# A change to a kernel

A Trainium2 kernel in raw Bass. Each change is traced through the code before it is run; then its result is given, and at the end why.

## The inputs

From the reference program:

~~~python
kernel_name = 'mk_flamingo_gated_d1_seqx_r4_fe80a8'
~~~

The reference program's inputs, by name, type and shape:

~~~text
x: float32 [32, 112, 256]
ctx_1024: float32 [32, 375, 256]
mask_BxS2_bk0: bool [32, 375]
g_xattn: float32 [1]
g_ffn: float32 [1]
L0_xattn_kv_gate: float32 []
L0_xattn_gamma_media: float32 [256]
L0_xattn_beta_media: float32 [256]
L0_xattn_gamma_lat: float32 [256]
L0_xattn_beta_lat: float32 [256]
L0_xattn_Wq: float32 [256, 512]
L0_xattn_Wk: float32 [256, 512]
L0_xattn_Wv: float32 [256, 512]
L0_xattn_Wout: float32 [512, 256]
L0_ffn_conf_w: float32 [8, 256]
L0_ffn_conf_b: float32 [8]
L0_ffn_gate_w: float32 [8, 1024, 256]
L0_ffn_up_w: float32 [8, 1024, 256]
L0_ffn_down_w: float32 [8, 256, 1024]
L0_ffn_wealth: float32 [8]
~~~

## The kernel

This version passes the check below. Parts that the changes do not touch are left out, as marked.

~~~python
from contextlib import ExitStack
import concourse.bass as bass
from concourse import mybir
F32 = mybir.dt.float32
F16 = mybir.dt.float16
BF16 = mybir.dt.bfloat16
I32 = mybir.dt.int32
U8 = mybir.dt.uint8
ALU = mybir.AluOpType
ACT = mybir.ActivationFunctionType
AX = mybir.AxisListType
P = 128
B, S, D = 32, 112, 256
SC = 375
CJ, CP = 3, 125
KD = D // P
H, DH = 8, 64
INNER = H * DH
MB = INNER // P
NK = SC + S + 1
QC = NK
TC = NK + S
KC = 4
KR = NK // KC
E, I = 8, 1024
IB = I // P
SCALE = DH ** -0.5
EPS = 1e-5
NEG = -1e30
PQ, PZ, PK, PV_, NPIECE = 0, 2, 4, 4 + MB, 4 + MB + KC
PRO = 2 + NPIECE
QB = MB // 2
SLOT_PIECES = {0: [PQ, PQ + 1], 2: [PK, PK + 1], 3: [PK + 2], 4: [PK + 3, PV_], 5: [PV_ + 1], 6: [PV_ + 2], 7: [PV_ + 3]}
SLOTS = 4
LN_MAX = D ** 0.5
TOP = 2.0 ** 14
P_TOP = 2.0 ** 12
TOK = B * S
PAIRS = B // 2
PADT = -(-(2 * S + P - 1) // P)
CAP = TOK + PADT * P - 2 * S
NT = (2 * TOK + E * (P - 1)) // P
XROWS = E * CAP + P
XW = D + 2
WCOL = 3 * KD * I
WG, WU, WD = 0, KD * I, 2 * KD * I
PIECES = 6
PCOL = WCOL // PIECES
AHEAD = 4
assert AHEAD * P * E <= 2 * (TOK - 8 * S)
RELOADS = 4
TURNED = (0, 1)
X_TOP = 2.0 ** 10
A_TOP = 2.0 ** -21
SPAN = 5
assert all(SPAN * p < -(-2 * (TOK - 8 * S) * p // (E * P)) for p in range(1, E))
ORDER = (0, 1, 2, 3, 4, 5, 6, 7)
QUADS = B // 4
RCHAIN = 20
QUAD_AT = {(1, 2): (1, 1, 0), (1, 4): (0, 1, 0), (1, 5): (0, 0, 2), (1, 6): (1, 0, 0), (1, 7): (1, 0, 0),
           (2, 2): (1, 1, 0), (2, 4): (0, 1, 0), (2, 5): (0, 0, 2), (2, 6): (1, 0, 0), (2, 7): (1, 0, 0),
           (3, 2): (1, 1, 0), (3, 4): (0, 1, 0), (3, 5): (0, 0, 2), (3, 6): (1, 0, 0)}
ECHAIN = 6
SPLIT_SQ = {(B - 1, h): (h,) for h in range(PIECES)}
SPLIT_AT = {(B - 1, 7): (0, 1), (B, 0): (2,), (B, 1): (3,), (B, 2): (4,), (B, 6): (5,)}
ORDER_AT = {2: (0, 1, 2), 4: (3, 4, 5), 5: (6, 7, 8), 6: (9, 10, 11)}
LAST_QUAD_AT = {(3, 2): (1, 1, 0), (3, 3): (2, 0, 0), (3, 4): (1, 1, 0)}
QUAD_STEPS = {1: 0, 2: 7, 3: 14}
PAIR_AT = {(B - 1, 5): (0, 1, 2, 3), (B - 1, 6): (4, 5, 6, 7, 8), (B - 1, 7): (9, 10, 11, 12, 13),
           (B, 3): (15, 16), (B, 4): (17, 18, 19),
           (B + 1, 2): (0, 1, 2, 3, 4), (B + 1, 3): (5, 6, 7, 8, 9), (B + 1, 4): (10, 11, 12, 13),
           (B + 1, 6): (15, 16), (B + 1, 7): (17, 18, 19)}
def build(nc, x, ctxt, mask, scal, lnw, wqkv, wout, confw, confbw, wffn, out):
    xs = nc.dram_tensor("routed_rows", (XROWS, XW), F32).ap()
    wsp = nc.dram_tensor("split_experts", (E - SLOTS, P, 2, WCOL), F16).ap()
    ctx = ExitStack()
    with ctx:
        def sem(name):
            return ctx.enter_context(nc.semaphore(name))
        def sb(name, shape, dt, stack=ctx):
            return stack.enter_context(nc.sbuf_tensor(name, shape, dt))
        def psum(name, shape, stack):
            return stack.enter_context(nc.psum_tensor(name, shape, F32))
        ident = sb("ident", [P, P], F32)
        scal_sb = sb("scal_sb", [P, 3], F32)
        gates = sb("gates", [P, 2], F32)
        minus_half = sb("minus_half", [P, 8], F32)
        counts = sb("counts", [1, E], F32)
        turn = sb("turn", [1, 64], F32)
        before = sb("before", [1, E, E], F32)
        nt_i = sb("nt_i", [1, E], I32)
        nt_f = sb("nt_f", [1, E], F32)
        nt_cum = sb("nt_cum", [1, E, E], F32)
        tile_end = sb("tile_end", [1, E], F32)
        tile_end_i = sb("tile_end_i", [1, E], I32)
        pad_row_i = sb("pad_row_i", [1, E], I32)
        past = sb("past", [1, 64, E], F32)
        jump = sb("jump", [1, E], F32)
        want = sb("want", [1, E], F32)
        key = sb("key", [1, E], F32)
        ahead = sb("ahead", [1, E, E], F32)
        rank = sb("rank", [1, E], F32)
        at_place = sb("at_place", [1, E, E], F32)
        placed = sb("placed", [1, E, E], F32)
        order_f = sb("order_f", [1, E], F32)
        order_i = sb("order_i", [1, E], I32)
        region = sb("region", [1, E + 1], F32)
        cnt_p = sb("cnt_p", [1, E], F32)
        past_jump = sb("past_jump", [1, 64, E], F32)
        t_exp = sb("t_exp", [1, 64], F32)
        t_row = sb("t_row", [1, 64], F32)
        t_exp_i = sb("t_exp_i", [1, 64], I32)
        t_row_i = sb("t_row_i", [1, 64], I32)
        reg_off = sb("reg_off", [1, E], F32)
        padrows = sb("padrows", [P, XW], F32)
        first_f = sb("first_f", [1, AHEAD], F32)
        first_i = sb("first_i", [1, AHEAD], I32)
        xt = [sb(f"xt{i}", [P, XW], F32) for i in range(AHEAD)]
        x1 = [sb(f"x1_{i}", [S, D], F32) for i in range(2)]
        filled = sb("filled", [S, E], F32)
        first_pref = sb("first_pref", [S, E], F32)
        tok_id = sb("tok_id", [S, 4], F32)
        zrow = sb("zrow", [S, 4, 2, XW], F32)
        lg = sb("lg", [S, 4, E], F32)
        ex = sb("ex", [S, 4, E], F32)
        bids = sb("bids", [S, 4, E], F32)
        tmp = sb("tmp", [S, 4, E], F32)
        top = sb("top", [S, 2, 4], F32)
        pick = sb("pick", [S, 4], F32)
        oh = sb("oh", [S, 2, 4, E], F32)
        both = sb("both", [S, 4, E], F16)
        gap = sb("gap", [S, 4], F32)
        gexp = sb("gexp", [S, 4], F32)
        w1 = sb("w1", [S, 4], F32)
        slot = sb("slot", [S, 4, E], F32)
        at_slot = sb("at_slot", [S, 2, 4, E], F32)
        slot_c = sb("slot_c", [S, 2, 4], F32)
        slot_i = sb("slot_i", [S, 2, 4], I32)
        ones = sb("ones", [P, P], F32)
        esq = sb("esq", [P, PIECES], F32)
        ebound = sb("ebound", [P, 3], F32)
        epow = sb("epow", [P, 3], F32)
# ... lines 143 to 261 left out
        s_xtp, s_xthi, s_xtlo, s_gu, s_silu, s_act = [sem(n) for n in (
            "s_xtp", "s_xthi", "s_xtlo", "s_gu", "s_silu", "s_act")]
        s_at, s_athi, s_atlo, s_down, s_yw, s_add = [sem(n) for n in (
            "s_at", "s_athi", "s_atlo", "s_down", "s_yw", "s_add")]
        def need(eng, semaphore, count):
            if not isinstance(count, int) or count > 0:
                eng.wait_ge(semaphore, count)
        def apart(eng):
            eng.sem_inc(s_carry, 1)
        def holds(b, lo, hi):
            return lo <= b <= hi if isinstance(b, int) else True
        def seq(b, n):
            if isinstance(b, int) and b > B - 3 and n >= PK:
                n -= KD
            return b * NPIECE + (PRO + n)
        def zseq(b, k):
            return k if isinstance(b, int) and b == 0 else seq(b - 2, PZ + k)
        def turned(t, i):
            return t * len(TURNED) + TURNED.index(i) + 1
        def in_place(p):
            return min(p, SLOTS)
        def constant(place, c):
            if isinstance(place, int):
                return consts[:, place, c:c + 1]
            return consts[:, bass.ds(place, 1), c:c + 1].rearrange("p e c -> p (e c)")
        def piece_cols(c):
            return slice(c * PCOL, (c + 1) * PCOL)
        block = ctx.enter_context(nc.Block())
        @block.sync
        def _(sp):
            def load_rows(b, p):
                need(sp, s_z, b - 1)
                need(sp, s_max, H * (b - 4) + 2)
                apart(sp)
                bb = bass.ds(b, 1)
                sp.dma_start(xc[p][:, :, :], ctxt[bb, :, :].rearrange("a (p j) d -> (a p) j d", j=CJ)).then_inc(s_xc[p], 16)
                sp.dma_start(xl[p][:, :], x[bb, :, :].rearrange("a s d -> (a s) d")).then_inc(s_xc[p], 16)
            def load_mask(b, p):
                need(sp, s_madd, b - 1)
                apart(sp)
                sp.dma_start(mraw[p][:, :], mask[bass.ds(b, 1), :].to_broadcast([S, SC])).then_inc(s_mask[p], 16)
            def load_residual(b, p):
                need(sp, s_x1, b - 1)
                apart(sp)
                sp.dma_start(xres[p][:, :], x[bass.ds(b, 1), :, :].rearrange("a s d -> (a s) d")).then_inc(s_xres[p], 16)
            def store_x1(b, p):
                sp.wait_ge(s_x1, b + 1)
                apart(sp)
                sp.dma_start(out[bass.ds(b * S, S), :], x1[p][:, :]).then_inc(s_x1st[p], 16)
# ... lines 311 to 319 left out
            def load_raw(p):
                e = sp.value_load(order_i[0:1, p:p + 1], min_val=0, max_val=E - 1)
                for c in range(PIECES):
                    need(sp, s_wlo, (p - 1) * PIECES + c + 1)
                    sp.dma_start(raw[:, piece_cols(c)],
                                 wffn[bass.ds(e, 1), :, piece_cols(c)].rearrange("a p c -> (a p) c")).then_inc(s_raw[c], 16)
# ... lines 326 to 337 left out
            def load_place(n):
                step_ = WCOL // RELOADS
                for c in range(RELOADS):
                    sp.dma_start(W2[:, n % SLOTS, :, c * step_:(c + 1) * step_],
                                 wsp[n - SLOTS, :, :, c * step_:(c + 1) * step_]).then_inc(s_there, 16)
                sp.wait_ge(s_there, 16 * RELOADS * (n + 1))
# ... lines 344 to 352 left out
            for n in range(SLOTS, E):
                last = sp.value_load(tile_end_i[0:1, n - SLOTS:n - SLOTS + 1], min_val=0, max_val=NT)
                sp.wait_ge(s_wput, 16 * (n - SLOTS + 1))
                sp.wait_ge(s_down, last + 1)
# ... lines 357 to 361 left out
        def _(pool):
# ... lines 363 to 387 left out
                def link(ins):
                    chain[0] += 1
                    ins.then_inc(s_rch, 1)
                    pool.wait_ge(s_rch, b * 7 + chain[0])
                    apart(pool)
# ... lines 393 to 404 left out
            def rows_lo(b, p):
                pool.wait_ge(s_zhi, b + 1)
                apart(pool)
                nc.gpsimd.tensor_tensor(zTs[p][:, 1, :, :], zT[:, :, :], zTs[p][:, 0, :, :], ALU.subtract).then_inc(s_zsplit, 1)
            def mask_bias(b, p):
                pool.wait_ge(s_mask[p], load_count(b, p, 16))
                need(pool, s_max, H * (b - 1))
                apart(pool)
                nc.gpsimd.tensor_scalar(madd[p][:, 0:SC].rearrange("q (j r) -> q j r", j=CJ),
                                        mraw[p][:, :].rearrange("q (r j) -> q j r", j=CJ),
                                        NEG, None, ALU.mult).then_inc(s_madd, 1)
            def rstd1(b):
                pool.wait_ge(s_mv1, b + 1)
                apart(pool)
                nc.gpsimd.tensor_scalar(rs1[:, 0:1], mv1[:, 1:2], EPS, None, ALU.add).then_inc(s_rch1, 1)
                pool.wait_ge(s_rch1, b + 1)
                apart(pool)
                nc.gpsimd.tensor_tensor(rs1[:, 1:2], rs1[:, 0:1], minus_half[0:S, 0:1], ALU.pow).then_inc(s_rs1, 1)
            def expert_pow(p):
                pool.wait_ge(s_ech, p * ECHAIN + 2)
                apart(pool)
                nc.gpsimd.tensor_tensor(epow[:, :], ebound[:, :], minus_half[:, 0:3], ALU.pow).then_inc(s_epow, 1)
            def load_raw(p, some):
                e = pool.value_load(order_i[0:1, p:p + 1], min_val=0, max_val=E - 1)
                for c in some:
                    pool.wait_ge(s_wlo, (p - 1) * PIECES + c + 1)
                    apart(pool)
                    pool.dma_start(raw[:, piece_cols(c)],
                                   wffn[bass.ds(e, 1), :, piece_cols(c)].rearrange("a p c -> (a p) c")).then_inc(s_rawp[c], 16)
            def scatter(n, half):
                pool.wait_ge(s_slots, n + 1)
                pool.wait_ge(s_zcopy, n * 4 + (half * 2 + 2))
                scatter_rows(half)
# ... lines 438 to 445 left out
            def scatter_rows(half):
                apart(pool)
                for g in (half * 2, half * 2 + 1):
                    for c in range(2):
                        pool.indirect_dma_start(xs[:, :], bass.IndirectOffsetOnAxis(ap=slot_i[:, c, g:g + 1], axis=0),
                                                zrow[:, g, c, :], None).then_inc(s_scat[half], 16)
            def load_count(b, p, step):
                return (b // 2 + 1) * step if isinstance(b, int) else (b - p) * (step // 2) + step
            def load_tile(t, k):
                early = isinstance(t, int) and t < AHEAD
                row = pool.value_load(first_i[0:1, t:t + 1] if early else t_row_i[0:1, t:t + 1] if isinstance(t, int) else t_row_i[0:1, bass.ds(t, 1)],
                                      min_val=0, max_val=E * CAP)
                pool.dma_start(xt[k][:, :], xs[bass.ds(row, P), :]).then_inc(s_xt[k], 16)
# ... lines 459 to 498 left out
            def add_tile(t, k):
                pool.wait_ge(s_yw, t + 1)
                apart(pool)
                pool.indirect_dma_start(out[:, :], bass.IndirectOffsetOnAxis(ap=xt[k][:, D:D + 1].bitcast(I32), axis=0),
                                        ysb[k % 2][:, :], None, compute_op=ALU.add).then_inc(s_add, 16)
            def step(t, k):
                if holds(t, 2, NT):
                    pool.wait_ge(s_add, t * 16 - 16)
                    apart(pool)
                if holds(t, AHEAD - 2, NT - 3):
                    load_tile(t + 2, (k + 2) % 4)
                p = t // SPAN + 1
                if p < E and t % SPAN == 3:
                    expert_pow(p)
                if holds(t, 1, NT):
                    add_tile(t - 1, (k - 1) % 4)
                if p < E - 1 and t % SPAN == 4:
# ... lines 516 to 524 left out
            for t in range(3):
                step(t, t % 4)
            for t in range(3, NT + 1):
                step(t, t % 4)
            pool.wait_ge(s_add, 16 * NT)
        @block.scalar
        def _(act):
# ... lines 532 to 549 left out
            def weights_hi(i):
                act.wait_ge(s_fit, 1)
                nc.scalar.activation(ws[:, 0, i, :], wr[:, i, :], ACT.Copy, scale=fit[:, i:i + 1]).then_inc(s_wsplit, 1)
            def norm_rows(b, p, part):
                if part == 0:
                    act.wait_ge(s_rstd, b + 1)
                    need(act, s_piece, 0 if isinstance(b, int) and b == 0 else zseq(b - 1, KD - 1) + 1)
                    for i in range(2):
                        nc.scalar.activation(z[0:CP, i, :], xc[p][:, i, :], ACT.Identity, bias=shift[0:CP, i:i + 1], scale=rs[0:CP, i:i + 1])
                else:
                    nc.scalar.activation(z[0:CP, 2, :], xc[p][:, 2, :], ACT.Identity, bias=shift[0:CP, 2:3], scale=rs[0:CP, 2:3])
                    nc.scalar.activation(z[0:S, 3, :], xl[p][:, :], ACT.Identity, bias=shift[0:S, 3:4], scale=rs[0:S, 3:4]).then_inc(s_z, 1)
# ... lines 562 to 569 left out
            def rows_hi(b, p):
                act.wait_ge(s_plo, zseq(b, KD - 1) + 1)
                nc.scalar.activation(zTs[p][:, 0, :, :], zT[:, :, :], ACT.Copy).then_inc(s_zhi, 1)
            def piece_hi(b, p, n):
# ... lines 574 to 577 left out
                elif n < PV_:
                    o, i = kT[p][:, 0, n - PK, :], src[:, 0:NK]
                else:
                    o, i = v[p][:, 0, n - PV_, :], src[0:KR, 0:INNER]
                nc.scalar.activation(o, i, ACT.Copy, scale=1.0 / TOP).then_inc(s_phi, 1)
            def exps(b, p, h):
                n = b * H + h
                act.wait_ge(s_max, n + 1)
                need(act, s_pt, n - 1)
                nc.scalar.activation(pr[h % 2][:, :], ms[h % 2][:, :], ACT.Exp, bias=nmax[p][:, h:h + 1], scale=-1.0,
                                     accum_out=rsum[p][:, h:h + 1]).then_inc(s_exp, 1)
            def probs_hi(b, h):
                n = b * H + h
                act.wait_ge(s_pt, n + 1)
                need(act, s_pv, n - 1)
                nc.scalar.activation(pT[h % 2][:, 0, :, 0:S], ptP[h % 2][0:KR, :, 0:S], ACT.Copy, scale=P_TOP).then_inc(s_pthi, 1)
            def heads_out_hi(b):
                act.wait_ge(s_aot, b + 1)
                nc.scalar.activation(aoT[:, 0, :, :], aoT_P, ACT.Copy, scale=1.0 / P_TOP).then_inc(s_aohi, 1)
            def norm2_out(b):
                act.wait_ge(s_z2t, b + 1)
                nc.scalar.activation(z2T[:, :, :], z2T_P, ACT.Copy).then_inc(s_z2c, 1)
            def copy_rows(b, g, n):
                act.wait_ge(s_z2, b + 1)
                need(act, s_scat[g // 2], n * 64)
                nc.scalar.activation(zrow[:, g, 0, 0:D], z2[g][:, :], ACT.Copy)
                nc.scalar.activation(zrow[:, g, 1, 0:D], z2[g][:, :], ACT.Copy).then_inc(s_zcopy, 1)
            def route_exps(rows, done):
                act.wait_ge(s_lg, done)
                nc.scalar.activation(ex[:, rows, :], lg[:, rows, :], ACT.Exp, scale=-1.0).then_inc(s_rexp, 1)
            def route_gap(rows, n):
                act.wait_ge(s_oh, n + 1)
                nc.scalar.activation(gexp[:, rows], gap[:, rows], ACT.Exp).then_inc(s_gexp, 1)
# ... lines 611 to 635 left out
                        copy_rows(b - 4, g, q - 1)
                    if h == 1 and g == 1 and routing:
                        route_exps(slice(0, 4), q * 4)
                    if h == 1 and g == 3 and routing:
                        route_gap(slice(0, 4), q - 1)
                    if isinstance(b, int) and (b, h) in SPLIT_SQ:
                        for c in SPLIT_SQ[(b, h)]:
                            expert_squares(0, c)
                    if isinstance(b, int) and (b, h) in SPLIT_AT:
                        for c in SPLIT_AT[(b, h)]:
                            expert_hi(0, c)
                    if isinstance(b, int) and b >= B - 1:
                        if (b, h) == (B - 1, 3):
                            route_exps(slice(0, 2), B - 2)
                        if (b, h) == (B, 1):
                            route_gap(slice(0, 2), QUADS - 1)
                            copy_rows(B - 4, 0, QUADS - 1)
                            copy_rows(B - 3, 1, QUADS - 1)
                        if (b, h) == (B, 5):
                            copy_rows(B - 2, 2, QUADS - 1)
                        if (b, h) == (B + 1, 1):
                            route_exps(slice(2, 4), B)
                            copy_rows(B - 1, 3, QUADS - 1)
                        if (b, h) == (B + 1, 5):
                            route_gap(slice(2, 4), QUADS)
            def expert_squares(p, c):
                if p < 2:
                    act.wait_ge(s_raw[c], 16 * (p + 1))
                else:
                    act.wait_ge(s_rawp[c], 16 * (p - 1))
                need(act, s_esq, p * PIECES + c)
                if c == 0:
                    need(act, s_bnd, p)
                nc.scalar.activation(junk[:, :], raw[:, piece_cols(c)], ACT.Square, accum_out=esq[:, c:c + 1]).then_inc(s_esq, 1)
            def expert_hi(p, c):
                if c == 0:
                    act.wait_ge(s_esc, p + 1)
                    if p == 0:
                        act.wait_ge(s_pv, H * (B - 1))
                    if p > SLOTS:
                        act.wait_ge(s_wput, 16 * (p - SLOTS))
                nc.scalar.activation(W2[:, in_place(p), 0, piece_cols(c)], raw[:, piece_cols(c)], ACT.Copy,
                                     scale=escale[:, c // 2:c // 2 + 1]).then_inc(s_whi, 1)
            def put_place(p):
                act.wait_ge(s_wlo, (p + 1) * PIECES)
                act.dma_start(wsp[p - SLOTS, :, :, :], W2[:, SLOTS, :, :]).then_inc(s_wput, 16)
            for part in range(2):
                norm_rows(0, 0, part)
            weights_hi(0)
            rows_out(0)
            weights_hi(1)
            rows_hi(0, 0)
            for i in range(2, 4):
                weights_hi(i)
            for part in range(2):
                norm_rows(1, 1, part)
            for n in range(NPIECE):
                if n == PZ:
                    rows_out(1)
                    rows_hi(1, 1)
                elif n != PZ + 1:
                    piece_hi(0, 0, n)
            for part in range(2):
                norm_rows(2, 0, part)
            for b in range(B + 2):
                body(b, b % 4, b // 4)
            def place_of(t):
                return 0 if t < 3 else act.value_load(t_exp_i[0:1, t:t + 1], min_val=0, max_val=E - 1)
            def tile_hi(t, q):
                act.wait_ge(s_xtp, t + 1)
                nc.scalar.activation(xT[q][:, 0, :, :], xP, ACT.Copy, scale=X_TOP).then_inc(s_xthi, 1)
            def silu(t, i, place):
                act.wait_ge(s_gu, t * 2 + (i + 1))
                need(act, s_act, (t - 1) * 2 + (i + 1))
                nc.scalar.activation(sg[i][:, :], gP[i][:, :], ACT.Silu, scale=constant(place, 0)).then_inc(s_silu, 1)
            def act_hi(t, q, i):
                if i in TURNED:
                    act.wait_ge(s_at, turned(t, i))
                else:
                    act.wait_ge(s_act, t * 2 + (i + 1))
                need(act, s_down, t)
                src = aP if i in TURNED else act_h[i]
                nc.scalar.activation(aT[q][i][:, 0, :, :].rearrange("p m s -> p (m s)"), src[:, :], ACT.Copy).then_inc(s_athi, 1)
            def step(t, k):
                q = k % 2
                if t < NT:
                    if t == 3:
                        act.wait_ge(s_tab, 1)
                    place = place_of(t)
                    silu(t, 0, place)
                    if 0 not in TURNED:
                        act_hi(t, q, 0)
                if t > 0:
                    act_hi(t - 1, 1 - q, 1)
                if t < NT - 1:
                    tile_hi(t + 1, 1 - q)
                if t < NT:
                    silu(t, 1, place)
                    if 0 in TURNED:
                        act_hi(t, q, 0)
                p, j = t // SPAN + 1, t % SPAN
                if p < E:
                    if j < 3:
                        for c in (2 * j, 2 * j + 1):
                            expert_squares(p, c)
                    else:
                        for c in range((j - 3) * 3, (j - 2) * 3):
                            expert_hi(p, c)
                if SLOTS < p <= E and j == 0:
                    put_place(p - 1)
            tile_hi(0, 0)
            for t in range(NT + 1):
                step(t, t % 4)
        @block.vector
        def _(dve):
            dve.wait_ge(s_ident, 4)
            nc.vector.tensor_copy(turn[:, :], iot[0:1, :])
            nc.vector.tensor_tensor(before[:, :, :], iot2[:, 1, :, :], iot2[:, 0, :, :], ALU.is_le)
            nc.vector.tensor_scalar(reg_off[:, :], iot[0:1, 0:E], float(CAP), None, ALU.mult)
            for g in range(4):
                nc.vector.tensor_scalar(tok_id[:, g:g + 1], iot[0:S, 0:1], float(g * S), None, ALU.add)
            nc.vector.tensor_scalar(padrows[:, D:D + 1].bitcast(I32), iot[:, 0:1], float(TOK), None, ALU.add).then_inc(s_dconst, 1)
            for e in range(E):
                nc.vector.memset(filled[:, e:e + 1], float(e * CAP))
                nc.vector.memset(first_pref[:, e:e + 1], float(E - e))
                nc.vector.memset(want[:, e:e + 1], float(ORDER[e] + 1))
            nc.vector.memset(region[:, E:E + 1], float(E * CAP))
            def load_count(b, p, step):
                return (b // 2 + 1) * step if isinstance(b, int) else (b - p) * (step // 2) + step
            def norm_stats(b, p):
                dve.wait_ge(s_xc[p], load_count(b, p, 32))
                for i in range(CJ):
                    nc.vector.bn_stats(bn[0:CP, i, :], xc[p][:, i, :])
                nc.vector.bn_stats(bn[0:S, 3, :], xl[p][:, :]).then_inc(s_bn, 1)
                dve.wait_ge(s_bn, b + 1)
                need(dve, s_rstd, b)
                apart(dve)
                for i in range(CJ):
                    nc.vector.bn_aggr(mv[0:CP, i, :], bn[0:CP, i, :])
                nc.vector.bn_aggr(mv[0:S, 3, :], bn[0:S, 3, :]).then_inc(s_mv, 1)
            def latents_out(b):
                need(dve, s_zsplit, b)
                for k in range(KD):
                    dve.wait_ge(s_phi, zseq(b, k) + 1)
                    src = fP[k][:, SC:SC + S]
                    nc.vector.tensor_scalar(zT[:, k, SC:SC + S], src, lnkv[:, 0, k:k + 1], lnkv[:, 1, k:k + 1], ALU.mult, ALU.add)
                    nc.vector.tensor_scalar(zT[:, k, QC:QC + S], src, lnv[:, 2, k:k + 1], lnv[:, 3, k:k + 1], ALU.mult, ALU.add).then_inc(s_plo, 1)
            def piece_lo(b, p, n):
                dve.wait_ge(s_phi, seq(b - 1, n) + 1)
                src = fP[n % 2]
                if n < PZ:
                    half = slice(n * QB, (n + 1) * QB)
                    o, hi, i = qT[p][:, 1, half, 0:S], qT[p][:, 0, half, 0:S], src[:, 0:QB * S].rearrange("p (m s) -> p m s", m=QB)
                elif n < PV_:
                    o, hi, i = kT[p][:, 1, n - PK, :], kT[p][:, 0, n - PK, :], src[:, 0:NK]
                else:
                    o, hi, i = v[p][:, 1, n - PV_, :], v[p][:, 0, n - PV_, :], src[0:KR, 0:INNER]
                nc.vector.scalar_tensor_tensor(out=o, in0=i, scalar=1.0 / TOP, in1=hi, op0=ALU.mult, op1=ALU.subtract).then_inc(s_plo, 1)
            def masked_max(b, p, h):
                n = b * H + h
                dve.wait_ge(s_sim, n + 1)
                need(dve, s_exp, n - 1)
                if h == 0:
                    dve.wait_ge(s_madd, b + 1)
                apart(dve)
                nc.vector.tensor_tensor_reduce(out=ms[h % 2][:, :], in0=simP[h % 2][0:S, 0:NK], in1=madd[p][:, :], scale=sim_undo[0:S, 0:1],
                                               scalar=3.0e38, op0=ALU.add, op1=ALU.min, accum_out=nmax[p][:, h:h + 1]).then_inc(s_max, 1)
            def probs_lo(b, h):
                n = b * H + h
                dve.wait_ge(s_pthi, n + 1)
                nc.vector.scalar_tensor_tensor(out=pT[h % 2][:, 1, :, 0:S], in0=ptP[h % 2][0:KR, :, 0:S], scalar=P_TOP,
                                               in1=pT[h % 2][:, 0, :, 0:S], op0=ALU.mult, op1=ALU.subtract).then_inc(s_ptlo, 1)
            def sums_inverse(b, p):
                dve.wait_ge(s_exp, b * H + H)
                nc.vector.reciprocal(rinv[:, :], rsum[p][:, :]).then_inc(s_rinv, 1)
            def heads_out(b, p):
                dve.wait_ge(s_pv, b * H + H)
                dve.wait_ge(s_rinv, b + 1)
                need(dve, s_aot, b)
                nc.vector.tensor_tensor(ao[:, :].rearrange("p (h d) -> p h d", h=H), oP[0:S, :].rearrange("p (h d) -> p h d", h=H),
                                        rinv[:, :].unsqueeze(2).to_broadcast([S, H, DH]), ALU.mult).then_inc(s_ao, 1)
            def heads_out_lo(b):
                dve.wait_ge(s_aohi, b + 1)
                nc.vector.scalar_tensor_tensor(out=aoT[:, 1, :, :], in0=aoT_P, scalar=1.0 / P_TOP, in1=aoT[:, 0, :, :],
                                               op0=ALU.mult, op1=ALU.subtract).then_inc(s_aolo, 1)
            def residual(b, p):
                dve.wait_ge(s_y, b + 1)
                dve.wait_ge(s_xres[p], load_count(b, p, 16))
# ... lines 824 to 832 left out
            def norm2(b, g):
                p = g % 2
                dve.wait_ge(s_rs1, b + 1)
                need(dve, s_zcopy, b - 3)
                nc.vector.tensor_scalar(z2[g][:, :], x1[p][:, :], mv1[:, 0:1], rs1[:, 1:2], ALU.subtract, ALU.mult).then_inc(s_z2, 1)
            def per_expert(ap, rows):
                return ap.unsqueeze(1).to_broadcast([S, rows.stop - rows.start, E])
            def per_batch(ap, rows):
                return ap.unsqueeze(2).to_broadcast([S, rows.stop - rows.start, E])
            chain = [0]
            def after_last(n):
                need(dve, s_route, n * RCHAIN + chain[0])
            def link(ins):
                chain[0] += 1
                ins.then_inc(s_route, 1)
            def route(n, rows, step):
# ... lines 849 to 852 left out
                elif step < 17:
                    weigh_choice(n, rows, step)
                else:
                    place(n, rows, step)
            def choose(n, rows, step):
# ... lines 858 to 862 left out
                after_last(n)
                c, m = (0, step - 3) if step < 8 else (1, step - 9)
                if step == 1:
                    link(nc.vector.reciprocal(bids[:, rows, :], tmp[:, rows, :]))
# ... lines 867 to 877 left out
                elif m == 3:
                    link(nc.vector.tensor_reduce(pick[:, rows], tmp[:, rows, :], AX.X, ALU.max))
                else:
                    link(nc.vector.tensor_tensor(oh[:, c, rows, :], per_expert(first_pref[:, :], rows), per_batch(pick[:, rows], rows), ALU.is_equal))
                if step == 13:
# ... lines 883 to 885 left out
            def route_rank(n, rows):
                dve.wait_ge(s_rank, n + 1)
                link(nc.vector.tensor_tensor(slot[:, rows, :], rank_P[:, rows, :], per_expert(filled[:, :], rows), ALU.add))
                after_last(n)
                link(nc.vector.tensor_tensor(filled[:, :], filled[:, :], tot_P, ALU.add))
            def weigh_choice(n, rows, step):
                if step == 15:
                    dve.wait_ge(s_gexp, n + 1)
                    link(nc.vector.tensor_scalar(w1[:, rows], gexp[:, rows], 1.0, None, ALU.add))
                else:
                    after_last(n)
                    link(nc.vector.reciprocal(w1[:, rows], w1[:, rows]))
            def place(n, rows, step):
                after_last(n)
                width = rows.stop - rows.start
                if step == 17:
                    for half in range(2):
                        if rows.start <= half * 2 < rows.stop:
                            need(dve, s_scat[half], (QUADS - 1 if rows.stop - rows.start == 2 else n) * 64)
                    nc.vector.tensor_scalar(zrow[:, rows, 0, D + 1:D + 2], w1[:, rows].unsqueeze(2), gates[0:S, 1:2], None, ALU.mult)
                    nc.vector.scalar_tensor_tensor(out=zrow[:, rows, 1, D + 1:D + 2], in0=w1[:, rows].unsqueeze(2), scalar=gates[0:S, 1:2],
# ... lines 907 to 911 left out
                elif step == 18:
# ... lines 913 to 915 left out
                    assert chain[0] == RCHAIN, chain[0]
                else:
                    nc.vector.tensor_copy(slot_i[:, :, rows], slot_c[:, :, rows]).then_inc(s_slots, 1)
            def over(ap):
                return ap.unsqueeze(1).to_broadcast([1, E, E])
            def count_rows():
                tlink(nc.vector.tensor_tensor(counts[:, :], filled[0:1, :], reg_off[:, :], ALU.subtract))
            def order_experts(step):
# ... lines 924 to 945 left out
                elif step == 10:
                    tlink(nc.vector.tensor_scalar(first_f[:, :], turn[:, 0:AHEAD], float(P), region[:, 0:1], ALU.mult, ALU.add))
                else:
                    nc.vector.tensor_copy(first_i[:, :], first_f[:, :]).then_inc(s_order, 1)
            def pad_rows():
                nc.vector.tensor_copy(pad_row_i[:, :], filled[0:1, :]).then_inc(s_padr, 1)
            tchain = [0]
            def tlink(ins):
                tchain[0] += 1
                ins.then_inc(s_tabch, 1)
                dve.wait_ge(s_tabch, tchain[0])
            def elink(p, n, ins):
                ins.then_inc(s_ech, 1)
                dve.wait_ge(s_ech, p * ECHAIN + n)
            def expert_bound(p, sums):
                dve.wait_ge(s_bnd, p + 1)
                elink(p, 1, nc.vector.tensor_reduce(ebound[:, :], sums[:, 0:PIECES].rearrange("p (m c) -> p m c", c=2), AX.X, ALU.add))
                elink(p, 2, nc.vector.tensor_scalar(ebound[:, :], ebound[:, :], 1e-18, None, ALU.max))
# ... lines 964 to 973 left out
            def expert_lo(p, c):
                dve.wait_ge(s_whi, p * PIECES + c + 1)
                nc.vector.scalar_tensor_tensor(out=W2[:, in_place(p), 1, piece_cols(c)], in0=raw[:, piece_cols(c)],
                                               scalar=escale[:, c // 2:c // 2 + 1], in1=W2[:, in_place(p), 0, piece_cols(c)],
                                               op0=ALU.mult, op1=ALU.subtract).then_inc(s_wlo, 1)
            todo = [0]
            def body(b, g, q):
# ... lines 981 to 984 left out
                for h in range(H):
                    def route_some(point):
                        at = LAST_QUAD_AT if b == B - 1 else QUAD_AT
                        if routing and (g, h) in at:
                            for _ in range(at[(g, h)][point]):
                                route(q - 1, slice(0, 4), todo[0])
                                todo[0] += 1
# ... lines 992 to 1000 left out
                    if holds(b, 0, B - 2):
                        for n in SLOT_PIECES.get(h, []):
                            piece_lo(b + 1, 1 - p, n)
                            if n == SLOT_PIECES[h][0]:
                                route_some(1)
                    else:
                        route_some(1)
                    if h == 4 and holds(b, 1, B):
# ... lines 1009 to 1011 left out
                    route_some(2)
                    if h == 2 and holds(b, 1, B):
                        heads_out(b - 1, 1 - p)
                    if isinstance(b, int) and (b, h) == (B, 3):
                        route_rank(QUADS - 1, slice(0, 2))
                        need(dve, s_route, (QUADS - 1) * RCHAIN + chain[0])
                        pad_rows()
                    if isinstance(b, int) and (b, h) == (B + 1, 5):
                        route_rank(QUADS, slice(2, 4))
                    if isinstance(b, int) and (b, h) in PAIR_AT:
                        for step in PAIR_AT[(b, h)]:
                            route(QUADS - 1 + (b == B + 1), slice(2, 4) if b == B + 1 else slice(0, 2), step)
                    if h < 2 and holds(b, 1, B):
                        probs_lo(b - 1, H - 2 + h)
                    if h >= 2 and holds(b, 0, B - 1):
                        probs_lo(b, h - 2)
                    if isinstance(b, int) and b == B - 4 and h in ORDER_AT:
                        for step in ORDER_AT[h]:
                            order_experts(step)
                    if isinstance(b, int) and (b, h) == (B - 1, 6):
                        expert_bound(0, fP[0])
                    if isinstance(b, int) and (b, h) == (B - 1, 7):
                        expert_scale(0)
                    if isinstance(b, int) and (b, h) in SPLIT_AT:
                        for c in SPLIT_AT[(b, h)]:
                            expert_lo(0, c)
                    if h == 5 and holds(b, 1, B):
                        residual(b - 1, 1 - p)
                    if holds(b, 0, B - 4):
                        if h == 3:
                            norm_stats(b + 3, 1 - p)
            def logits(b, g):
                dve.wait_ge(s_logit, b + 1)
                nc.vector.tensor_tensor(lg[:, g, :], lg_P, confb[:, 0, :], ALU.add).then_inc(s_lg, 1)
            dve.wait_ge(s_cld, 64)
            nc.vector.tensor_scalar(lnkv[:, :, :], lnv[:, 2:4, :], scal_sb[:, 2:3], None, ALU.mult).then_inc(s_lnkv, 1)
            norm_stats(0, 0)
            dve.wait_ge(s_mv, 1)
            norm_stats(1, 1)
            def slink(n, ins):
                ins.then_inc(s_sch, 1)
                dve.wait_ge(s_sch, n)
            def weights_lo(i):
                dve.wait_ge(s_wsplit, i + 1)
                return nc.vector.scalar_tensor_tensor(out=ws[:, 1, i, :], in0=wr[:, i, :], scalar=fit[:, i:i + 1], in1=ws[:, 0, i, :],
                                                      op0=ALU.mult, op1=ALU.subtract)
            dve.wait_ge(s_bound, 1)
            slink(1, nc.vector.tensor_reduce(bound[:, 4:5], simP[0][:, 4:8], AX.X, ALU.add))
            slink(2, nc.vector.tensor_scalar(bound[:, 4:5], bound[:, 4:5], 2.0, 1e-30, ALU.mult, ALU.max))
            slink(3, nc.vector.tensor_scalar(bound[:, 0:4], simP[0][:, 0:4], 1e-30, None, ALU.max))
            dve.wait_ge(s_small, 1)
            slink(4, nc.vector.tensor_scalar(small[:, :].bitcast(I32), small[:, :].bitcast(I32), 0x7F800000, None, ALU.bitwise_and))
            nc.vector.tensor_scalar(fit[:, :], small[:, :], TOP, None, ALU.mult).then_inc(s_fit, 1)
            dve.wait_ge(s_fit, 1)
            nc.vector.tensor_scalar(lnkv[:, :, :], lnkv[:, :, :], fit[:, 4:5], None, ALU.mult)
            nc.vector.tensor_scalar(lnv[:, :, :], lnv[:, :, :], fit[:, 4:5], None, ALU.mult).then_inc(s_fit, 1)
            slink(5, nc.vector.tensor_scalar(held[:, :], fit[:, 0:3], small[:, 4:5], None, ALU.mult))
            nc.vector.tensor_tensor(twice[:, 0:1], held[:, 0:1], held[:, 1:2], ALU.mult)
            slink(6, nc.vector.tensor_tensor(twice[:, 1:2], held[:, 2:3], fit[:, 3:4], ALU.mult))
            slink(7, nc.vector.reciprocal(undo[:, :], twice[:, :]))
            nc.vector.tensor_scalar(sim_undo[:, :], undo[:, 0:1], -SCALE, None, ALU.mult)
            dve.wait_ge(s_gate, 1)
            nc.vector.tensor_scalar(gates[:, 0:1], gates[:, 0:1], undo[:, 1:2], None, ALU.mult).then_inc(s_fit, 1)
            weights_lo(0)
            dve.wait_ge(s_fit, 3)
            latents_out(0)
            weights_lo(1).then_inc(s_wready, 1)
            weights_lo(2)
            weights_lo(3).then_inc(s_wready, 1)
            norm_stats(2, 0)
            dve.wait_ge(s_const, 1)
            nc.vector.tensor_copy(earlier_h[:, :], earlier[:, :])
            nc.vector.memset(ones_h[:, :], 1.0)
            for n in range(NPIECE):
                if n == PZ:
                    latents_out(1)
                elif n != PZ + 1:
                    piece_lo(0, 0, n)
            for b in range(B + 2):
                body(b, b % 4, b // 4)
            def place_of(t):
                return 0 if t < 3 else dve.value_load(t_exp_i[0:1, t:t + 1], min_val=0, max_val=E - 1)
            def tile_lo(t, q):
                dve.wait_ge(s_xthi, t + 1)
                nc.vector.scalar_tensor_tensor(out=xT[q][:, 1, :, :], in0=xP, scalar=X_TOP, in1=xT[q][:, 0, :, :],
                                               op0=ALU.mult, op1=ALU.subtract).then_inc(s_xtlo, 1)
            def gated(t, i, place):
                dve.wait_ge(s_silu, t * 2 + (i + 1))
                if i in TURNED:
                    need(dve, s_at, turned(t - 1, i))
                nc.vector.scalar_tensor_tensor(out=act_h[i][:, :], in0=uP[i][:, :], scalar=constant(place, 2), in1=sg[i][:, :],
                                               op0=ALU.mult, op1=ALU.mult).then_inc(s_act, 1)
            def act_lo(t, q, i):
                dve.wait_ge(s_athi, t * 2 + (i + 1))
                src = aP if i in TURNED else act_h[i]
                nc.vector.tensor_tensor(aT[q][i][:, 1, :, :].rearrange("p m s -> p (m s)"), src[:, :],
                                        aT[q][i][:, 0, :, :].rearrange("p m s -> p (m s)"), ALU.subtract).then_inc(s_atlo, 1)
            def weigh(t, k, place):
                dve.wait_ge(s_down, t + 2)
                need(dve, s_add, (t - 1) * 16)
                nc.vector.tensor_scalar(ysb[k % 2][:, :], yP, xt[k][:, D + 1:D + 2], constant(place, 1), ALU.mult, ALU.mult).then_inc(s_yw, 1)
            def step(t, k, place, last_place):
                q = k % 2
                p, j = t // SPAN + 1, t % SPAN
                if t < NT:
                    gated(t, 0, place)
                    if 0 not in TURNED:
                        act_lo(t, q, 0)
                if t > 0:
                    act_lo(t - 1, 1 - q, 1)
                if t < NT - 1:
                    tile_lo(t + 1, 1 - q)
                if p < E and j == 3:
                    expert_bound(p, bP)
                if t < NT:
                    gated(t, 1, place)
                    if 0 in TURNED:
                        act_lo(t, q, 0)
                if p < E and j == 3:
                    expert_scale(p)
                if t > 0:
                    weigh(t - 1, (k - 1) % 4, last_place)
                if p < E and j >= 3:
                    for c in range((j - 3) * 3, (j - 2) * 3):
                        expert_lo(p, c)
            def tile_table():
                count_rows()
                tlink(nc.vector.tensor_tensor(placed[:, :, :], at_place[:, :, :], over(counts[0:1, :]), ALU.mult))
                tlink(nc.vector.tensor_reduce(cnt_p[:, :], placed[:, :, :], AX.X, ALU.add))
                tlink(nc.vector.tensor_scalar(nt_i[:, :], cnt_p[:, :], float(P - 1), None, ALU.add))
                tlink(nc.vector.tensor_scalar(nt_i[:, :], nt_i[:, :], P.bit_length() - 1, None, ALU.arith_shift_right))
                tlink(nc.vector.tensor_copy(nt_f[:, :], nt_i[:, :]))
                tlink(nc.vector.tensor_tensor(nt_cum[:, :, :], before[:, :, :], over(nt_f[:, :]), ALU.mult))
                tlink(nc.vector.tensor_reduce(tile_end[:, :], nt_cum[:, :, :], AX.X, ALU.add))
                tlink(nc.vector.tensor_copy(tile_end_i[:, :], tile_end[:, :]))
                tlink(nc.vector.tensor_tensor(past[:, :, :], turn[:, :].unsqueeze(2).to_broadcast([1, 64, E]),
                                              tile_end[:, :].unsqueeze(1).to_broadcast([1, 64, E]), ALU.is_ge))
                tlink(nc.vector.tensor_reduce(t_exp[:, :], past[:, :, :], AX.X, ALU.add))
                tlink(nc.vector.tensor_scalar(t_exp_i[:, :], t_exp[:, :], float(E - 1), None, ALU.min))
                tlink(nc.vector.tensor_tensor(jump[:, :], region[:, 1:E + 1], region[:, 0:E], ALU.subtract))
                tlink(nc.vector.scalar_tensor_tensor(out=jump[:, :], in0=nt_f[:, :], scalar=-float(P), in1=jump[:, :], op0=ALU.mult, op1=ALU.add))
                tlink(nc.vector.tensor_tensor(past_jump[:, :, :], past[:, :, :], jump[:, :].unsqueeze(1).to_broadcast([1, 64, E]), ALU.mult))
                tlink(nc.vector.tensor_reduce(t_row[:, :], past_jump[:, :, :], AX.X, ALU.add))
                tlink(nc.vector.scalar_tensor_tensor(out=t_row[:, :], in0=turn[:, :], scalar=float(P), in1=t_row[:, :], op0=ALU.mult, op1=ALU.add))
                tlink(nc.vector.tensor_scalar(t_row[:, :], t_row[:, :], region[:, 0:1], None, ALU.add))
                nc.vector.tensor_scalar(t_row_i[:, :], t_row[:, :], float(E * CAP), None, ALU.min).then_inc(s_tab, 1)
            tile_lo(0, 0)
            place = None
            for t in range(NT + 1):
                last_place, place = place, None if t == NT else place_of(t)
                step(t, t % 4, place, last_place)
                if t == 0:
                    tile_table()
        @block.tensor
        def _(pe):
            PARTS = [(0, 0), (0, 1), (1, 0)]
            def product(o, lhs, rhs, blocks):
                todo = [(k, a, c) for k in range(blocks) for a, c in PARTS]
                for n, (k, a, c) in enumerate(todo):
                    last = nc.tensor.matmul(o, lhs(k, a), rhs(k, c), start=n == 0, stop=n == len(todo) - 1)
                return last
            def weight(i):
                return ws[:, :, i, :].rearrange("p h (k c) -> p h k c", k=KD)
            def bank_free(number):
                need(pe, s_phi, number - 1)
                need(pe, s_plo, number - 1)
            def rows_T(b):
                pe.wait_ge(s_z, b + 1)
                for k in range(KD):
                    bank_free(zseq(b, k))
                    for i in range(CJ):
                        nc.tensor.transpose(fP[k][:, i * CP:(i + 1) * CP], z[0:CP, i, k * P:(k + 1) * P], ident[0:CP, 0:CP])
                    nc.tensor.transpose(fP[k][:, SC:SC + S], z[0:S, 3, k * P:(k + 1) * P], ident[0:S, 0:S]).then_inc(s_piece, 1)
            def piece(b, p, n):
                if n == PQ:
                    pe.wait_ge(s_zsplit, b + 1)
                bank_free(seq(b - 1, n))
                o = fP[n % 2]
                if n < PZ:
                    for m in range(QB):
                        c = (n * QB + m) * P
                        last = product(o[:, m * S:(m + 1) * S], lambda k, a: weight(0)[:, a, k, c:c + P],
                                       lambda k, a: zTs[p][:, a, k, QC:QC + S], KD)
                elif n < PV_:
                    m = n - PK
                    last = product(o[:, 0:NK], lambda k, a: weight(1)[:, a, k, m * P:(m + 1) * P],
                                   lambda k, a: zTs[p][:, a, k, 0:NK], KD)
                else:
                    c = n - PV_
                    last = product(o[:, 0:INNER], lambda k, a: zTs[p][:, a, k, c * KR:c * KR + P],
                                   lambda k, a: weight(2)[:, a, k, :], KD)
                last.then_inc(s_piece, 1)
            def sims(b, p, h):
                n = b * H + h
                pe.wait_ge(s_plo, seq(b - 1, PK + h // 2) + 1)
                need(pe, s_max, n)
                for t, (a, c) in enumerate(PARTS):
                    for i in range(2):
                        r = slice(i * DH, (i + 1) * DH)
                        last = nc.tensor.matmul(simP[i][:, 0:NK], qT[p][r, a, h // 2, :], kT[p][r, c, h // 2, :],
                                                start=t == 0, stop=t == len(PARTS) - 1)
                        if t == len(PARTS) - 1:
                            last.then_inc(s_sim, 1)
            def probs_T(b, h):
                n = b * H + h
                pe.wait_ge(s_exp, n + 1)
                need(pe, s_ptlo, n - 1)
                for c in range(KC):
                    last = nc.tensor.transpose(ptP[h % 2][0:KR, c, 0:S], pr[h % 2][:, c * KR:(c + 1) * KR], ident[0:S, 0:S])
                last.then_inc(s_pt, 1)
# ... lines 1222 to 1229 left out
            def heads_T(b):
                pe.wait_ge(s_ao, b + 1)
                need(pe, s_z2c, b)
                for m in range(MB):
                    last = nc.tensor.transpose(aoT_P[:, m, :], ao[:, m * P:(m + 1) * P], ident[0:S, 0:S])
                last.then_inc(s_aot, 1)
            def out_proj(b):
                pe.wait_ge(s_aolo, b + 1)
                wo = ws[:, :, 3, :].rearrange("p h (m d) -> p h m d", m=MB)
                product(y_P, lambda k, a: aoT[:, a, k, :], lambda k, a: wo[:, a, k, :], MB).then_inc(s_y, 1)
            def norm2_T(b, g):
                pe.wait_ge(s_z2, b + 1)
                for k in range(KD):
                    last = nc.tensor.transpose(z2T_P[:, k, :], z2[g][:, k * P:(k + 1) * P], ident[0:S, 0:S])
                last.then_inc(s_z2t, 1)
            def confidences(b):
                pe.wait_ge(s_z2c, b + 1)
                need(pe, s_lg, b)
                for k in range(KD):
                    last = nc.tensor.matmul(lg_P, z2T[:, k, :], confT[:, k, :], start=k == 0, stop=k == KD - 1)
                last.then_inc(s_logit, 1)
# ... lines 1251 to 1259 left out
            def expert_sums(p, sums):
                pe.wait_ge(s_esq, (p + 1) * PIECES)
                need(pe, s_ech, p * ECHAIN)
                nc.tensor.matmul(sums[:, 0:PIECES], ones[:, :], esq[:, :], start=True, stop=True).then_inc(s_bnd, 1)
# ... lines 1264 to 1313 left out
            def tile_T(t, k):
                pe.wait_ge(s_xt[k], t // 4 * 16 + 16 if isinstance(t, int) else (t - k) * 4 + 16)
                need(pe, s_xtlo, t)
                for i in range(KD):
                    last = nc.tensor.transpose(xP[:, i, :], xt[k][:, i * P:(i + 1) * P], ident[:, :])
                last.then_inc(s_xtp, 1)
            W2_bytes = W2[:, :, :, :].rearrange("p s h c -> p (s h c)").bitcast(U8)
            def weights_of(byte, a, off, n):
                return W2_bytes[:, bass.ds(byte + (a * WCOL + off) * 2, n * 2)].bitcast(F16)
            def byte_of(place):
                return place % SLOTS * (2 * WCOL * 2)
            def gate_up(t, q, i, slot_):
# ... lines 1326 to 1328 left out
                for o, w in ((gP[i], WG), (uP[i], WU)):
                    if i in TURNED:
                        col = w + i * 512
                        last = product(o[:, :], lambda k, a: xT[q][:, a, k, :],
# ... lines 1333 to 1339 left out
            def act_T(t, i):
                pe.wait_ge(s_act, t * 2 + (i + 1))
                need(pe, s_atlo, t * 2 + i)
                for m in range(IB // 2):
                    last = nc.tensor.transpose(aP[:, m * P:(m + 1) * P], act_h[i][:, m * P:(m + 1) * P], ident[:, :])
                last.then_inc(s_at, 1)
            def down(t, q, slot_):
                pe.wait_ge(s_atlo, t * 2 + 2)
                need(pe, s_yw, t)
                product(yP, lambda k, a: aT[q][k // 4][:, a, k % 4, :],
                        lambda k, a: weights_of(slot_, a, WD + k * D, D), IB).then_inc(s_down, 1)
            def place_of(t):
                return 0 if t < 3 else pe.value_load(t_exp_i[0:1, t:t + 1], min_val=0, max_val=E - 1)
            def weights_there(place):
                pe.wait_ge(s_wlo, place * PIECES + PIECES)
                pe.wait_ge(s_there, place * (16 * RELOADS) + 16 * RELOADS)
            def step(t, k, byte, last_byte):
                q = k % 2
                if t < NT:
                    gate_up(t, q, 0, byte)
                if t > 0:
                    act_T(t - 1, 1)
                if t < NT - 1:
                    tile_T(t + 1, (k + 1) % 4)
                if t // SPAN + 1 < E and t % SPAN == 3:
                    expert_sums(t // SPAN + 1, bP)
                if t < NT:
                    gate_up(t, q, 1, byte)
                place = next_byte = None
                if t == 2:
                    pe.wait_ge(s_tab, 1)
                if t < NT - 1:
                    place = place_of(t + 1)
                    next_byte = byte_of(place)
                if t < NT and 0 in TURNED:
                    act_T(t, 0)
                if t > 0:
                    down(t - 1, 1 - q, last_byte)
                if t < NT - 1:
                    weights_there(place)
                return next_byte
# ... lines 1381 to 1383 left out
            byte, last_byte = 0, None
            for t in range(NT + 1):
                next_byte = step(t, t % 4, byte, last_byte)
                byte, last_byte = next_byte, byte
def kernel(**inputs):
# ... lines 1389 to 1393 left out
    def blocks(w):
        r, c = w.shape[-2:]
        w = w.reshape(w.shape[:-2] + (r // P, P, c))
        return np.moveaxis(w, -3, -2).reshape(w.shape[:-3] + (P, r // P * c))
# ... lines 1398 to 1411 left out
    aps = {k: nc.dram_tensor(k, w.shape, mybir.dt.from_np(w.dtype), kind="ExternalInput").ap() for k, w in data.items()}
    out = nc.dram_tensor("out", (TOK + P, D), F32, kind="ExternalOutput").ap()
# ... lines 1414 to 1417 left out
~~~

## The check

Each version is built for the chip and then run in the instruction-level simulator with its race detector on. The run must end, and the outputs must be finite and agree with the reference within bounds. A version can fail by a data race, a semaphore race, a deadlock, NaN or inf, wrong values, a read of memory that it has not written, or a refusal by the build. The simulator fills memory that was never written with NaN and refuses most reads of bytes that still belong to an earlier tile. The race detector takes semaphore waits and drains, with what follows from them, as order. Queue order serves between TensorE's matmuls and transposes, except in the row-tile case below; on another engine it does not order a compute instruction's write after an earlier compute instruction's read, whatever the distance. It also counts as data races, when nothing orders them, two engines on one PSUM bank and 32-partition quadrant, reads included; two matmuls from different row tiles of one tiling mode into one bank and quadrant; and two Pool instructions in which different Q7 cores both read or both write the same 16 partitions, the cores being counted from each operand's start partition. A wait on an engine's compute instruction covers its earlier compute instructions. Most reads of SBUF or PSUM bytes last written under another tensor's name are refused, padding included.

## Change 1, to the kernel above

~~~diff
--- before.py
+++ after.py
@@ -49,7 +49,7 @@
 AHEAD = 4
 assert AHEAD * P * E <= 2 * (TOK - 8 * S)
 RELOADS = 4
-TURNED = (0, 1)
+TURNED = (1,)
 X_TOP = 2.0 ** 10
 A_TOP = 2.0 ** -21
 SPAN = 5
@@ -723,13 +723,13 @@
                         act.wait_ge(s_tab, 1)
                     place = place_of(t)
                     silu(t, 0, place)
-                    if 0 not in TURNED:
-                        act_hi(t, q, 0)
                 if t > 0:
                     act_hi(t - 1, 1 - q, 1)
                 if t < NT - 1:
                     tile_hi(t + 1, 1 - q)
                 if t < NT:
+                    if 0 not in TURNED:
+                        act_hi(t, q, 0)
                     silu(t, 1, place)
                     if 0 in TURNED:
                         act_hi(t, q, 0)
@@ -1099,6 +1099,8 @@
                 dve.wait_ge(s_silu, t * 2 + (i + 1))
                 if i in TURNED:
                     need(dve, s_at, turned(t - 1, i))
+                else:
+                    need(dve, s_atlo, (t - 1) * 2 + (i + 1))
                 nc.vector.scalar_tensor_tensor(out=act_h[i][:, :], in0=uP[i][:, :], scalar=constant(place, 2), in1=sg[i][:, :],
                                                op0=ALU.mult, op1=ALU.mult).then_inc(s_act, 1)
             def act_lo(t, q, i):
@@ -1115,12 +1117,12 @@
                 p, j = t // SPAN + 1, t % SPAN
                 if t < NT:
                     gated(t, 0, place)
-                    if 0 not in TURNED:
-                        act_lo(t, q, 0)
                 if t > 0:
                     act_lo(t - 1, 1 - q, 1)
                 if t < NT - 1:
                     tile_lo(t + 1, 1 - q)
+                if t < NT and 0 not in TURNED:
+                    act_lo(t, q, 0)
                 if p < E and j == 3:
                     expert_bound(p, bP)
                 if t < NT:
~~~

### Trace

1. The diff, hunk by hunk.
- `TURNED = (1,)`: half 0 leaves the turned set. This affects `turned()`, `act_hi`, `act_lo`, `gated`, `gate_up`, and PE's `act_T(t, 0)`.
- ACT `step`: `act_hi(t, q, 0)` now follows `act_hi(t - 1, 1 - q, 1)` and `tile_hi`. It touches `act_h[0]`, `aT[q][0]` and `s_athi`.
- DVE `gated`: an `else` adds `need(dve, s_atlo, (t - 1) * 2 + (i + 1))`.
- DVE `step`: `act_lo(t, q, 0)` now follows `tile_lo` and precedes `expert_bound`. It touches `aT[q][0]` and `s_atlo`.

2. `turned(t, i)` becomes `t * 1 + 0 + 1` for i = 1. PE issues `act_T(t-1, 1)` at step t and skips `act_T(t, 0)`, so `s_at` reaches t + 1 after `act_T(t, 1)`. `act_hi(0, 1)` waits for 1, a middle trip t = 20 for 21, and the last for NT. `gated(t, 1)` waits for t; at t = 0 `need` drops it. The counts match.

3. Do `s_athi` values still name the intended instruction? ACT order is `act_hi(0,0)`=1, `act_hi(0,1)`=2, `act_hi(1,0)`=3, `act_hi(1,1)`=4. In general `act_hi(t,i)` produces 2t+i+1, exactly what `dve.wait_ge(s_athi, t * 2 + (i + 1))` asks. At t = NT only half 1 of NT-1 remains, ending at 2·NT.

4. DVE has the same order: `act_lo(0,0)`=1, `act_lo(0,1)`=2, `act_lo(1,0)`=3. `down(t)` waits `s_atlo` at 2t+2, so both halves have landed. One engine makes all increments of each semaphore, so no mixture can satisfy a wait early.

5. Can `gated(t, 0)` overwrite `act_h[0]` too early? Its readers are now `act_hi(t-1,0)` on ACT and `act_lo(t-1,0)` on DVE. The new wait is 2t-1: dropped at t = 0, 1 at t = 1, 39 at t = 20. That value is `act_lo(t-1,0)`, which itself waited for `act_hi(t-1,0)`. Both reads are covered. For half 1, `s_at` at t covers the transpose that reads `act_h[1]`.

6. Is `act_h[0]` visible to its new readers? `act_hi(t,0)` waits `s_act` at 2t+1, produced by `gated(t,0)`. `act_lo(t,0)` follows through `s_athi`. This matters because the Trainium skill's VectorE page says the engine's drain does not make a same-engine read after write safe; here semaphores carry it.

7. `aT[q][0]` is reused after two tiles. `weigh` reads `yP` of `down(t)` at `s_down` t+2, so `s_down` carries one earlier increment. `act_hi`'s `need(act, s_down, t)` therefore means `down(t-2)`, the last reader of that parity. The low half follows the high half.

8. `aP` is now touched only by half 1. `act_T(t,1)` waits `s_atlo` 2t+1, beyond `act_lo(t-1,1)` at 2t. TensorE thus writes after both readers are finished, leaving no bank collision there.

9. Is there a wait cycle? At t = 1: ACT runs `silu(1,0)`, `act_hi(0,1)` needing `s_at` 1, `tile_hi(2)`, `act_hi(1,0)` needing `s_act` 3, then `silu(1,1)`. DVE runs `gated(1,0)` giving `s_act` 3 beforehand, then `act_lo(0,1)`, `tile_lo(2)`, `act_lo(1,0)`. PE's `act_T(0,1)` needs `s_act` 2 and `s_atlo` 1, both from DVE step 0. `down(0)` needs `s_atlo` 2, made before PE's result is required. `act_hi(t,0)` wants `down(t-2)`, issued at PE step t-1. At NT, the remaining half-1 chain and `down(NT-1)` have all producers. Every printed edge points backward.

10. Operands: `act_lo(t,0)` takes `act_h[0]` and `aT[q][0]`, both SBUF, from partition 0; `act_hi` copies SBUF to SBUF. These are legal. `constant(place, c)` is used per partition, which now means hidden units rather than rows. The expert sums are formed with a `ones` matmul, so every partition holds the same bounds, consistent with a uniform constant.

11. The non-turned branch of `gate_up` is left out, as are its opening waits. It must write `gP[0]` and `uP[0]` already turned and in the `k % 4` block order `down` reads. Nothing printed contradicts that; its stationary operand being taken at a register offset also stays unseen.

12. The riskiest new access is `gated(t,0)` rewriting `act_h[0]`, closed by `need(dve, s_atlo, (t - 1) * 2 + (i + 1))`. The moves also keep both counters in tile order. The forecast is a pass, with the unseen `gate_up` branch as the remaining doubt.

Verdict before the run: it passes the check (chance of passing: 85 in 100).

### Result

The version passed the check.

## Why change 1 passed

A near version failed with a data race:

~~~text
RaceCondition: Single-core race (core 0)
READ(aT01) without proper synchronization with prior op WRITE(aT01) which is DVE instruction #2077, but this READ is only synchronized with DVE instructions through #2076.
Prior Instruction I-12825 : DVE TensorTensor wait:S[s_athi]>=2 out=[dt.float16@aT01_set+512:[[1024, 128], [1, 512]]] in=[dt.float32@aP_set:[[512, 128], [1, 512]], dt.float16@aT01_set:[[1024, 128], [1, 512]]] op=AluOpType.subtract  update:S[s_atlo]++1
[cut]
~~~

From that version to this one:

~~~diff
--- before.py
+++ after.py
@@ -724,6 +724,4 @@
                     place = place_of(t)
                     silu(t, 0, place)
-                    if 0 not in TURNED:
-                        act_hi(t, q, 0)
                 if t > 0:
                     act_hi(t - 1, 1 - q, 1)
@@ -731,4 +729,6 @@
                     tile_hi(t + 1, 1 - q)
                 if t < NT:
+                    if 0 not in TURNED:
+                        act_hi(t, q, 0)
                     silu(t, 1, place)
                     if 0 in TURNED:
@@ -1100,4 +1100,6 @@
                 if i in TURNED:
                     need(dve, s_at, turned(t - 1, i))
+                else:
+                    need(dve, s_atlo, (t - 1) * 2 + (i + 1))
                 nc.vector.scalar_tensor_tensor(out=act_h[i][:, :], in0=uP[i][:, :], scalar=constant(place, 2), in1=sg[i][:, :],
                                                op0=ALU.mult, op1=ALU.mult).then_inc(s_act, 1)
@@ -1116,10 +1118,10 @@
                 if t < NT:
                     gated(t, 0, place)
-                    if 0 not in TURNED:
-                        act_lo(t, q, 0)
                 if t > 0:
                     act_lo(t - 1, 1 - q, 1)
                 if t < NT - 1:
                     tile_lo(t + 1, 1 - q)
+                if t < NT and 0 not in TURNED:
+                    act_lo(t, q, 0)
                 if p < E and j == 3:
                     expert_bound(p, bP)
~~~

The most exposed place is `s_atlo` as read by `down`: `pe.wait_ge(s_atlo, t * 2 + 2)` names `act_lo(t, q, 1)` only if the increments come in tile order. The code decides this, with the checker's rule that waits make the order.

In the near version half 0 runs early. `act_hi(1, q, 0)` raises `s_athi` to 2 before `act_hi(0, q, 1)`, and `act_lo(1, q, 0)` raises `s_atlo` to 2 before `act_lo(0, q, 1)`. PE's `down(0)` waits for 2, which no longer covers the write of the low half of `aT[0][1]`.

The message fits: the prior op is a DVE subtract with `aP` as an input, waiting `s_athi` >= 2 and writing `aT01`, DVE instruction #2077, while the read is covered only through #2076. The reading instruction is cut; it is likely a matmul of `down(0)`, with #2077 `act_lo(0, q, 1)` and #2076 `act_lo(1, q, 0)`.

The passing version puts `act_hi(t, q, 0)` and `act_lo(t, q, 0)` after the half-1 calls of tile t - 1, so each counter again runs (0,0), (0,1), (1,0), (1,1). Before the change, half 0 was issued after `silu(t, 1, place)` and `gated(t, 1, place)`, so also after the half-1 calls of tile t - 1, which kept the same order.

On a chip. No chip run of this version is shown, and a pass in the simulator leaves that open.

The trace in hindsight. The forecast was right. Steps 3 and 4 decided it: with both engines in tile order, `act_hi(t, q, i)` and `act_lo(t, q, i)` each make count 2t + i + 1, so `down(t)` at 2t + 2 covers both halves. The near version's message shows what those counts guard against. 

Step 11 left open the non-turned branch of `gate_up`, whose lines are not printed; the pass settles that doubt for the simulator. Step 7's one earlier `s_down` increment is also unprinted and was inferred from `s_down` at t + 2 in `weigh`. Step 10's uniform constants lean partly on `expert_scale`, left out.

To carry over. When a change moves producers that share one counting semaphore, list the increments in the new issue order on each engine and check that every waited count still names the intended instruction.
